# A change to a kernel

A Trainium2 kernel in raw Bass. Each change is traced through the code before it is run; then its result is given, and at the end why.

## The inputs

From the reference program:

~~~python
kernel_name = 'mk_metaformer_d1_conv_nchw1024_r2_adc235'
~~~

The reference program's inputs, by name, type and shape:

~~~text
x: float32 [4, 512, 24, 24]
L0_conv_global_token: float32 [1, 1, 128]
L0_conv_in_proj_w: float32 [512, 128]
L0_conv_conv_w: float32 [256, 4]
L0_conv_conv_b: float32 [256]
L0_conv_x_proj_w: float32 [40, 256]
L0_conv_dt_proj_w: float32 [256, 8]
L0_conv_dt_proj_b: float32 [256]
L0_conv_A_log: float32 [256, 16]
L0_conv_D: float32 [256]
L0_conv_out_proj_w: float32 [128, 256]
L0_ffn_memory_tokens: float32 [256, 128, 512]
L0_ffn_memory_router: float32 [512, 256]
~~~

## The kernel

This version passes the check below. Parts that the changes do not touch are left out, as marked.

~~~python
from contextlib import ExitStack
import concourse.bass as bass
from concourse import mybir
from concourse.bass import ds
F32 = mybir.dt.float32
BF16 = mybir.dt.bfloat16
U32 = mybir.dt.uint32
ACT = mybir.ActivationFunctionType
ALU = mybir.AluOpType
P = 128
BATCH, DIM, HH, WW = 4, 512, 24, 24
Q = DIM // P
HALVES = 2
NS = 16
RANK = 8
TAPS = 4
HIST = TAPS - 1
ROWS = 4
CHUNKS = HH // ROWS
TOK = ROWS * WW
T = TOK * Q
UNITS = CHUNKS * BATCH
SLOT = HIST + T
TOPK = 8
MEM, MT = 256, 128
BC = 2 * NS
PARTS = 3
DTROW = PARTS * BC
XROWS = DTROW + RANK
XP_M = XROWS
NEG_LIMIT = -44.0
EPS_C, EPS_T = 1e-6, 1e-5
LOG_C, LOG_D, LOG_G, LOG_H = 0.34222454, 1.83313539, 0.33814541, 1.75319741 ** 2
POOL_STATES = (3, 5, 7, 9, 11)
NPOOL = len(POOL_STATES)
NDVE = NS - NPOOL
HRING, MRING, CRING = 8, 4, 4
LAG = 3
GRP = 4
STAGES_PER_UNIT = NS + NPOOL
def dve_index(n):
    return sum(1 for m in range(n) if m not in POOL_STATES)
def pool_index(n):
    return POOL_STATES.index(n)
def staged(s):
    return [("B", s + 3)] * (s + 3 in POOL_STATES) + [("C", s + 2)]
def stage_index(kind, n):
    order = [("C", 0), ("C", 1)] + [use for s in range(NS - 2) for use in staged(s)]
    return order.index((kind, n))
def build(nc, x, tok, w_in, conv_w, conv_b, xp_w, dt_w, dt_b, a_log, dvec, op_w, mem, router, out):
    ctx = ExitStack()
    with ctx:
        def sb(name, shape, dt=F32):
            return ctx.enter_context(nc.sbuf_tensor(name, shape, dt))
        def sem(name):
            return ctx.enter_context(nc.semaphore(name))
        X = sb("X", [P, UNITS * T])
        XN = sb("XN", [P, (UNITS + BATCH) * SLOT])
        CAR = sb("CAR", [P, (UNITS + BATCH) * NS * HALVES])
        SCAN = sb("SCAN", [P, (HRING + MRING) * HALVES * T])
        HB = SCAN[:, 0:HRING * HALVES * T].rearrange("p (r h t) -> p r h t", r=HRING, h=HALVES)
        M = SCAN[:, HRING * HALVES * T:].rearrange("p (r h t) -> p r h t", r=MRING, h=HALVES)
        UDT = sb("UDT", [P, 6 * HALVES * T])
        UDTv = UDT[:, :].rearrange("p (k r h t) -> p k r h t", k=3, r=2, h=HALVES)
        U, DT, DTU = (UDTv[:, k] for k in range(3))
        CS = sb("CS", [P, CRING, T])
        BS = sb("BS", [P, 2, T])
        XC = sb("XC", [P, Q, TOK]); SQ = sb("SQ", [P, Q, TOK])
        LNV = sb("LNV", [P, TOK]); RSTD = sb("RSTD", [P, TOK])
        XC2 = sb("XC2", [P, Q, TOK]); SQ2 = sb("SQ2", [P, Q, TOK])
        LNV2 = sb("LNV2", [P, TOK]); RSTD2 = sb("RSTD2", [P, TOK])
        SG = sb("SG", [P, HALVES, T])
        SGZ = sb("SGZ", [P, HALVES, T])
        SE = sb("SE", [P, HALVES, T])
        SR = sb("SR", [P, HALVES, T])
        SS = sb("SS", [P, HALVES, T])
        GZ = sb("GZ", [P, HALVES, T])
        VV = sb("VV", [P, HALVES, T])
        PT = sb("PT", [DTROW, 2, T], BF16)
        PART = sb("PART", [DTROW, T], BF16)
        LESS = sb("LESS", [DTROW, PARTS - 1])
        XDT = sb("XDT", [P, T])
        WT = sb("WT", [P, HALVES, TAPS, P])
        WZT = sb("WZT", [P, HALVES, P])
        XPT = sb("XPT", [P, HALVES, XP_M])
        DTW = sb("DTW", [P, HALVES, P])
        OPT = sb("OPT", [P, HALVES, P])
        DD = sb("DD", [P, HALVES, P])
        IDENT = sb("IDENT", [P, P]); MEANW = sb("MEANW", [P, P])
        SEL = sb("SEL", [DTROW, BC, P], BF16)
        A = sb("A", [P, HALVES, NS]); AE = sb("AE", [P, HALVES, NS])
        CB_ = sb("conv_bias", [P, HALVES]); DV = sb("DV", [P, HALVES])
        CW = sb("CW", [P, HALVES, TAPS])
        EPSC = sb("EPSC", [P, 1]); EPST = sb("EPST", [P, 1])
        LOGB = sb("LOGB", [P, 2])
        RW = sb("RW", [P, Q, MEM])
        WNAT = SCAN[:, 0:512].rearrange("p (k c) -> p k c", k=4)
        WSC = SCAN[:, 512:1536].rearrange("p (k c) -> p k c", k=8)
        OPNAT = SCAN[:, 1536:1792]
        XPNAT = SCAN[0:RANK + BC, 1792:2048]
        DTNAT = SCAN[:, 2048:2048 + 2 * (XROWS + 1)].rearrange("p (k c) -> p k c", k=2)
        TKC = SCAN[:, 2304:2305]
        TU = SCAN[:, 2306:2308]; TSG = SCAN[:, 2308:2310]; TUC = SCAN[:, 2310:2312]
        TL = SCAN[:, 2312:2314]; TR = SCAN[:, 2576:2578]; TS = SCAN[:, 2578:2580]; TDT = SCAN[:, 2314:2316]; TDU = SCAN[:, 2316:2318]
        UB = SCAN[:, 2320:2576].rearrange("p (k c) -> p k c", k=2)
        GR = 16
        G = SCAN[:, 0:GR * DIM].rearrange("p (r d) -> p r d", r=GR)
        WI = UDT[:, 0:BATCH * TOPK * P].rearrange("p (k t) -> p k t", t=P)
# ... lines 109 to 111 left out
        SCO = SCAN[0:BATCH, GR * DIM + 64:GR * DIM + 64 + MEM]
        TOP = SCAN[0:BATCH, GR * DIM + 320:GR * DIM + 328]
        NMX = SCAN[0:BATCH, GR * DIM + 328:GR * DIM + 329]
        WEX = SCAN[0:BATCH, GR * DIM + 336:GR * DIM + 344]
        WSUM = SCAN[0:BATCH, GR * DIM + 344:GR * DIM + 345]
        WRC = SCAN[0:BATCH, GR * DIM + 345:GR * DIM + 346]
        WNM = SCAN[0:BATCH, GR * DIM + 352:GR * DIM + 360]
        WDG = SCAN[0:BATCH, GR * DIM + 360:GR * DIM + 392].rearrange("p (b k) -> p b k", b=BATCH)
        WBC = SCAN[:, GR * DIM + 400:GR * DIM + 432]
        IDX = sb("IDX", [BATCH, TOPK], U32)
        ONE4 = sb("ONE4", [BATCH, P])
        Yp = ctx.enter_context(nc.psum_tensor("Yp", [P, HALVES, 512], F32))
        DA = ctx.enter_context(nc.psum_tensor("DA", [P, HALVES, 512], F32))
        BB = ctx.enter_context(nc.psum_tensor("BB", [P, 512], F32))
        ST = ctx.enter_context(nc.psum_tensor("ST", [P, 512], F32))
        PP = ctx.enter_context(nc.psum_tensor("PP", [P, HALVES, 512], F32))
        STAT = PP[:, 1, 0:TOK]; STAT2 = PP[:, 0, 0:TOK]
        PPT = PP[:, :, 0:T]
        w_loaded = sem("w_loaded"); x0_loaded = sem("x0_loaded"); x_loaded = sem("x_loaded")
        ffn_loaded = sem("ffn_loaded")
        const_ready = sem("const_ready")
        zeroed = sem("zeroed")
# ... lines 134 to 138 left out
        conv_ready = sem("conv_ready"); clamped = sem("clamped"); sg_chain = sem("sg_chain")
# ... lines 140 to 142 left out
        relu_done = sem("relu_done"); sq_e_ready = sem("sq_e_ready"); cr_ready = sem("cr_ready"); r2_ready = sem("r2_ready"); m1_done = sem("m1_done"); dt_ready = sem("dt_ready"); dtu_ready = sem("dtu_ready")
# ... lines 144 to 156 left out
        N_WLOADS = 11
        block = ctx.enter_context(nc.Block())
        def unit_x(j):
            return X[:, ds(j * T, T)].rearrange("p (q t) -> p q t", q=Q)
        def unit_seq(j):
            return XN[:, ds(j * SLOT + HIST, T)]
        def by_row_parity(ap_qt, r1):
            return ap_qt[:, 2 * r1:2 * r1 + 2, :].rearrange("p r (h w) -> p h w r", w=WW)
        def seq_rows(ap_t, r1):
            return ap_t.rearrange("p (h r w s) -> p h r w s", h=ROWS, r=2, w=WW)[:, :, r1]
        def over_q(ap):
            return ap.unsqueeze(1).broadcast_to([P, Q, TOK])
        def over_halves(ap):
            return ap.unsqueeze(1).broadcast_to([P, HALVES, T])
        def positive(eng, s, v):
            if isinstance(v, int) and v <= 0:
                return
            assert isinstance(v, int) or v.min_val > 0
            eng.wait_ge(s, v)
        def run_units(eng, step, first_main=None):
            def unit(J, par, main=True, front=True, back=True, norm=True):
                prev = back
                for s in range(NS):
                    step(J, par, s, main, front, back, prev, norm)
            unit(-2, 0, main=False, front=False, back=False)
            unit(-1, 1, main=False, back=False)
            if first_main:
                first_main()
            unit(0, 0, back=False)
            unit(1, 1)
            with eng.Fori(1, (UNITS - 2) // 2) as i:
                unit(2 * i, 0)
                unit(2 * i + 1, 1)
            unit(UNITS - 2, 0, norm=False)
            unit(UNITS - 1, 1, front=False, norm=False)
            unit(UNITS, 0, main=False, front=False, norm=False)
        @block.sync
        def _(sp):
            xv = x.rearrange("b (p q) (c s) w -> c p b q (s w)", q=Q, s=ROWS)
            ov = out.rearrange("b (p q) (c s) w -> c b p q (s w)", q=Q, s=ROWS)
            Xc = X[:, :].rearrange("p (c b q t) -> p c b q t", c=CHUNKS, b=BATCH, q=Q)
            sp.dma_start(WNAT, w_in.rearrange("(k e) c -> e k c", e=P)).then_inc(w_loaded, 16)
            sp.dma_start(Xc[:, 0, 0], xv[0, :, 0]).then_inc(x0_loaded, 16)
            sp.dma_start(CW[:, :, :], conv_w.rearrange("(k e) t -> e k t", e=P)).then_inc(w_loaded, 16)
            sp.dma_start(OPNAT, op_w).then_inc(w_loaded, 16)
            sp.dma_start(XPNAT, xp_w).then_inc(w_loaded, 16)
            sp.dma_start(CB_[:, :], conv_b.rearrange("(k e) -> e k", e=P), allow_slow_non_contiguous=True).then_inc(w_loaded, 16)
            sp.dma_start(DV[:, :], dvec.rearrange("(k e) -> e k", e=P), allow_slow_non_contiguous=True).then_inc(w_loaded, 16)
            sp.dma_start(AE[:, :, :], a_log.rearrange("(k e) n -> e k n", e=P)).then_inc(w_loaded, 16)
            sp.dma_start(TKC, tok.rearrange("a b c -> c (a b)"), allow_slow_non_contiguous=True).then_inc(w_loaded, 16)
            sp.wait_ge(zeroed, 1)
            sp.dma_start(DTNAT[:, :, DTROW:XROWS],
                         dt_w.rearrange("(k e) r -> e k r", e=P)).then_inc(w_loaded, 16)
            sp.dma_start(DTNAT[:, :, XROWS:XROWS + 1],
                         dt_b.rearrange("(k e r) -> e k r", e=P, r=1), allow_slow_non_contiguous=True).then_inc(w_loaded, 16)
            sp.dma_start(RW[:, :, :], router.rearrange("(p q) m -> p q m", q=Q)).then_inc(w_loaded, 16)
            for b in range(1, BATCH):
                sp.dma_start(Xc[:, 0, b], xv[0, :, b]).then_inc(x_loaded, 16)
            for c in range(1, CHUNKS):
                for b in range(BATCH):
                    sp.dma_start(Xc[:, c, b], xv[c, :, b]).then_inc(x_loaded, 16)
            def store(c, b, j):
                sp.wait_ge(out_ready, j + 1)
                sp.dma_start(ov[ds(c, 1), ds(b, 1)].rearrange("c b p q t -> (c b p) q t"),
                             unit_seq(j).rearrange("p (q t) -> p q t", q=Q)).then_inc(stored, 16)
            with sp.Fori(2, CHUNKS) as c:
                with sp.Fori(0, BATCH) as b:
                    store(c, b, c * BATCH + b)
            sp.wait_ge(idx_ready, 1)
            sp.wait_ge(ysum_done, NS * UNITS)
            for b in range(BATCH):
                if b >= 2:
                    sp.wait_ge(g_used, b - 1)
                for k in range(TOPK):
                    m = sp.value_load(IDX[b:b + 1, k:k + 1], min_val=0, max_val=MEM - 1)
                    sp.dma_start(G[:, (b % 2) * TOPK + k, :],
                                 mem[ds(m, 1)].rearrange("a t d -> (a t) d")).then_inc(g_loaded[b], 16)
            sp.wait_ge(comb_done, BATCH)
            for c in range(2):
                for b in range(BATCH):
                    sp.dma_start(ov[c, b], unit_seq(c * BATCH + b).rearrange("p (q t) -> p q t", q=Q))\
                        .then_inc(stored, 16)
            sp.wait_ge(stored, 16 * UNITS)
        @block.gpsimd
        def _(pool):
# ... lines 242 to 251 left out
            for b in range(BATCH):
                pool.memset(XN[:, b * SLOT:b * SLOT + HIST - 1], 0.0).then_inc(const_ready, 1)
            pool.wait_ge(zeroed, 3)
            pool.affine_select(out=IDENT[:, :], in_=IDENT[:, :], compare_op=ALU.not_equal, fill=1.0,
                               base=0, pattern=[[-1, P]], channel_multiplier=1).then_inc(const_ready, 1)
            for part in range(PARTS):
                if part:
                    pool.wait_ge(zeroed, 3 + part)
                pool.affine_select(out=SEL[:, :, :], in_=SEL[:, :, :], compare_op=ALU.not_equal, fill=1.0,
                                   base=-part * BC, pattern=[[-1, BC], [0, P]],
                                   channel_multiplier=1).then_inc(zeroed if part < PARTS - 1 else const_ready, 1)
            pool.wait_ge(w_loaded, 16 * N_WLOADS)
            for b in range(BATCH):
                pool.tensor_copy(XN[:, b * SLOT + HIST - 1:b * SLOT + HIST], TKC).then_inc(const_ready, 1)
            def step(J, par, s, main, front, back, prev, norm):
                f, k, g, N = J + 1, J - 1, J + 2, NS * J + s
                fp = kp = 1 - par
                if main and (s > 0 or prev) or (s == 0 and prev):
                    n1 = (s - 1) % NS
                    unit1 = J if s else J - 1
                    pool.wait_ge(scan_done, 2 * N)
                    pool.wait_ge(st_copied, STAGES_PER_UNIT * unit1 + stage_index("C", n1) + 1)
                    positive(pool, ysum_done, N - MRING)
                    pool.tensor_tensor(M[:, n1 % MRING], HB[:, n1 % HRING],
                                       over_halves(CS[:, n1 % CRING]), ALU.mult).then_inc(m_ready, 1)
                if main and s + 2 in POOL_STATES:
                    n2 = s + 2
                    pool.wait_ge(st_copied, STAGES_PER_UNIT * J + stage_index("B", n2) + 1)
                    pool.wait_ge(dtu_ready, J + 1)
                    pool.wait_ge(car_saved, 4 * BATCH + 4 * J + (n2 - HRING) // GRP + 1)
                    pool.tensor_tensor(HB[:, n2 % HRING], DTU[:, par], over_halves(BS[:, pool_index(n2) % 2]),
                                       ALU.mult).then_inc(dbu_pool, 1)
                if front and s == 11:
                    pool.wait_ge(sq_e_ready, f + 1)
                    pool.tensor_tensor(SE[:, :, :], SE[:, :, :], SR[:, :, :], ALU.mult).then_inc(cr_ready, 1)
                if back and s == 13:
                    pool.wait_ge(rstd2_ready, k + 1)
                    pool.tensor_tensor(XC2[:, :, :], XC2[:, :, :], over_q(RSTD2[:, :]), ALU.mult)\
                        .then_inc(xh2_done, 1)
                if back and s == 14:
                    pool.wait_ge(xh2_done, k + 1)
                    pool.tensor_tensor(unit_seq(k).rearrange("p (q t) -> p q t", q=Q), XC2[:, :, :], unit_x(k),
                                       ALU.add).then_inc(out_ready, 1)
                if front and s == 13:
                    pool.wait_ge(dt_ready, f + 1)
                    pool.tensor_tensor(DTU[:, fp], DT[:, fp], U[:, fp], ALU.mult).then_inc(dtu_ready, 1)
                if norm and s == 15:
                    pool.wait_ge(rstd_ready, g + 1)
                    for r1 in range(2):
                        pool.tensor_tensor(seq_rows(unit_seq(g), r1), by_row_parity(XC[:, :, :], r1),
                                           by_row_parity(over_q(RSTD[:, :]), r1), ALU.mult).then_inc(xn_part, 1)
                    pool.wait_ge(xn_part, 2 * (g + 1))
                    pool.tensor_copy(XN[:, ds((g + BATCH) * SLOT, HIST)],
                                     XN[:, ds(g * SLOT + T, HIST)]).then_inc(xn_ready, 1)
            run_units(pool, step)
        @block.scalar
        def _(act):
# ... lines 309 to 348 left out
            def decay(J, par, n, N, h):
                positive(act, scan_done, 2 * N - 1 + h)
                act.activation(DA[:, h, 0:T], DT[:, par, h], ACT.Exp, scale=A[:, h, n:n + 1])\
                    .then_inc(da_ready, 1)
            def step(J, par, s, main, front, back, prev, norm):
                f, k, g, N = J + 1, J - 1, J + 2, NS * J + s
                fp = kp = 1 - par
                if main:
                    if s < NS - 1:
# ... lines 358 to 360 left out
                    if s < NS - 1 or front:
                        if n1 == 0:
                            act.wait_ge(dt_ready, unit + 1)
                        decay(unit, upar, n1, N + 1, 0)
                        act.wait_ge(st_ready, STAGES_PER_UNIT * unit + stage_index("C", n1) + 1)
                        positive(act, m_ready, N + 2 - CRING)
                        act.activation(CS[:, n1 % CRING], ST[:, 0:T], ACT.Copy).then_inc(st_copied, 1)
                        decay(unit, upar, n1, N + 1, 1)
                    for n in [n for kind, n in staged(s) if kind == "B"]:
                        act.wait_ge(st_ready, STAGES_PER_UNIT * J + stage_index("B", n) + 1)
                        positive(act, dbu_pool, NPOOL * J + pool_index(n) - 1)
                        act.activation(BS[:, pool_index(n) % 2], ST[:, 0:T], ACT.Copy).then_inc(st_copied, 1)
                if front and s == 3:
                    act.wait_ge(clamped, 2 * f + 2)
                    positive(act, u_ready, f)
                    act.activation(SG[:, :, :], U[:, fp], ACT.Exp, scale=-1.0).then_inc(sg_chain, 1)
                    act.wait_ge(sg_chain, 2 * f + 1)
                    act.activation(SG[:, :, :], SG[:, :, :], ACT.Ln, bias=1.0).then_inc(sg_chain, 1)
                if front and s == 4:
                    act.wait_ge(sg_chain, 2 * f + 2)
                    act.activation(SG[:, :, :], SG[:, :, :], ACT.Exp, scale=-1.0).then_inc(sg_ready, 1)
                if front and s == 5:
# ... lines 383 to 389 left out
                if front and s == 8:
                    act.wait_ge(dtp_ready, f + 1)
                    positive(act, dt_ready, f)
                    act.activation(SE[:, :, :], PPT, ACT.Abs).then_inc(sp_chain, 1)
                    act.activation(DT[:, fp], PPT, ACT.Relu).then_inc(relu_done, 1)
                if front and s == 9:
                    act.wait_ge(sp_chain, 3 * f + 1)
# ... lines 397 to 403 left out
                if back and s == 11:
                    act.wait_ge(xc2_ready, k + 1)
                    act.activation(SQ2[:, :, :], XC2[:, :, :], ACT.Square).then_inc(sq2_ready, 1)
                if front and s == 11:
                    act.wait_ge(cr_ready, f + 1)
                    act.activation(SR[:, :, :], SE[:, :, :], ACT.Square, scale=1.0 / LOG_C).then_inc(r2_ready, 1)
                if front and s == 12:
                    act.wait_ge(r2_ready, 2 * f + 1)
                    act.activation(SS[:, :, :], SR[:, :, :], ACT.Square, bias=LOGB[:, 1:2]).then_inc(r2_ready, 1)
                if back and s == 12:
                    act.wait_ge(var2_ready, k + 1)
                    act.activation(LNV2[:, :], STAT2, ACT.Ln, bias=EPST[:, 0:1]).then_inc(ln2_done, 1)
                    act.wait_ge(ln2_done, k + 1)
                    positive(act, out_ready, k)
                    act.activation(RSTD2[:, :], LNV2[:, :], ACT.Exp, scale=-0.5).then_inc(rstd2_ready, 1)
                if norm and s == 13:
                    act.wait_ge(xc_ready, g + 1)
                    positive(act, var_ready, g)
                    act.activation(SQ[:, :, :], XC[:, :, :], ACT.Square).then_inc(sq_ready, 1)
                if main and s == 13:
                    act.wait_ge(z_clamped, J + 1)
                    positive(act, gz_ready, J)
                    act.activation(SGZ[:, :, :], GZ[:, :, :], ACT.Exp, scale=-1.0).then_inc(sgz_chain, 1)
                if norm and s == 14:
                    act.wait_ge(var_ready, g + 1)
                    act.activation(LNV[:, :], STAT, ACT.Ln, bias=EPSC[:, 0:1]).then_inc(ln_done, 1)
                    act.wait_ge(ln_done, g + 1)
                    positive(act, xn_ready, g)
                    act.activation(RSTD[:, :], LNV[:, :], ACT.Exp, scale=-0.5).then_inc(rstd_ready, 1)
# ... lines 433 to 438 left out
            def first_main():
                act.wait_ge(dt_ready, 1)
                decay(0, 0, 0, 0, 0)
                act.wait_ge(st_ready, 1)
                act.activation(CS[:, 0], ST[:, 0:T], ACT.Copy).then_inc(st_copied, 1)
                decay(0, 0, 0, 0, 1)
# ... lines 445 to 454 left out
        def _(pe):
# ... lines 456 to 482 left out
            last.then_inc(set_pe, 1)
            def spread_b(unit, par, n):
                before = NDVE * unit + dve_index(n)
                positive(pe, dbu_dve, before)
                pe.matmul(BB[:, 0:T], SEL[:, n], PT[:, par], start=True, stop=True).then_inc(b_ready, 1)
            def spread_b_pool(unit, par, n):
                pe.wait_ge(st_copied, STAGES_PER_UNIT * unit + stage_index("B", n))
                pe.matmul(ST[:, 0:T], SEL[:, n], PT[:, par], start=True, stop=True).then_inc(st_ready, 1)
            def spread_c(unit, par, n):
                positive(pe, st_copied, STAGES_PER_UNIT * unit + stage_index("C", n))
                pe.matmul(ST[:, 0:T], SEL[:, NS + n], PT[:, par], start=True, stop=True).then_inc(st_ready, 1)
            def step(J, par, s, main, front, back, prev, norm):
                f, k, g, N = J + 1, J - 1, J + 2, NS * J + s
                fp = kp = 1 - par
                if main:
                    if s + 2 < NS and s + 2 not in POOL_STATES:
                        spread_b(J, par, s + 2)
                    elif s + 2 >= NS and front:
                        spread_b(J + 1, 1 - par, s + 2 - NS)
                if main and s + 3 in POOL_STATES:
                    spread_b_pool(J, par, s + 3)
                if main and s >= LAG or prev and s < LAG:
                    n3 = (s - LAG) % NS
                    pe.wait_ge(m_ready, N - LAG + 1)
# ... lines 507 to 512 left out
                if main and s == 7:
                    for h in range(HALVES):
                        pe.matmul(Yp[:, h, 0:T], DD[:, h], U[:, par, h], start=False, stop=False)
                if front and s < 3:
                    if s == 0:
                        pe.wait_ge(xn_ready, f + 1)
                        positive(pe, relu_done, f)
                        positive(pe, z_clamped, J)
                        positive(pe, ln2_done, k)
                    for m in range(s * 3, min(s * 3 + 3, HALVES * TAPS)):
                        h, tap = m // TAPS, m % TAPS
                        if m == TAPS:
                            pe.wait_ge(ln_done, g)
                        last = pe.matmul(PP[:, h, 0:T], WT[:, h, tap], XN[:, ds(f * SLOT + tap, T)],
                                         start=tap == 0, stop=tap == TAPS - 1)
                        if tap == TAPS - 1:
                            last.then_inc(conv_ready, 1)
                if front and s == 5:
                    pe.wait_ge(u_ready, f + 1)
                    for h in range(HALVES):
                        last = pe.matmul(PP[0:XROWS, 1, 0:T], XPT[:, h], U[:, fp, h], start=h == 0, stop=h == 1)
                    last.then_inc(xp_ready, 1)
                if back and s == 5:
                    pe.wait_ge(v_ready, k + 1)
                    if front:
                        pe.wait_ge(clamped, 2 * f + 1)
# ... lines 539 to 551 left out
                if back and s == 9:
                    pe.wait_ge(x2_ready, k + 1)
                    if front:
                        pe.wait_ge(relu_done, f + 1)
                    for q in range(Q):
                        last = pe.matmul(STAT2, MEANW[:, :], unit_x(k)[:, q], start=q == 0, stop=q == Q - 1)
                    last.then_inc(mean2_ready, 1)
                if main and s == 10:
                    if back:
                        pe.wait_ge(xc2_ready, k + 1)
                    elif front:
                        pe.wait_ge(relu_done, f + 1)
                    for h in range(HALVES):
                        last = pe.matmul(PP[:, h, 0:T], WZT[:, h], unit_seq(J), start=True, stop=True)
                    last.then_inc(z_ready, 1)
                if norm and s == 12:
                    if isinstance(g, int) and g == 0:
                        pe.wait_ge(x0_loaded, 16)
                    else:
                        pe.wait_ge(x_loaded, 16 * (UNITS - 1))
                    if main:
                        pe.wait_ge(z_clamped, J + 1)
                    elif front:
                        pe.wait_ge(relu_done, f + 1)
                    for q in range(Q):
                        last = pe.matmul(STAT, MEANW[:, :], unit_x(g)[:, q], start=q == 0, stop=q == Q - 1)
                    last.then_inc(mean_ready, 1)
                if back and s == 12:
                    if main:
                        pe.wait_ge(z_clamped, J + 1)
                    pe.wait_ge(sq2_ready, k + 1)
                    for q in range(Q):
                        last = pe.matmul(STAT2, MEANW[:, :], SQ2[:, q], start=q == 0, stop=q == Q - 1)
                    last.then_inc(var2_ready, 1)
                if norm and s == 14:
                    pe.wait_ge(sq_ready, g + 1)
                    for q in range(Q):
                        last = pe.matmul(STAT, MEANW[:, :], SQ[:, q], start=q == 0, stop=q == Q - 1)
                    last.then_inc(var_ready, 1)
                if main and s < NS - 2:
                    spread_c(J, par, s + 2)
                elif main and front:
                    spread_c(J + 1, 1 - par, s + 2 - NS)
            def first_main():
                pe.wait_ge(parts_ready, 1)
                spread_b(0, 0, 0)
                spread_c(0, 0, 0)
                spread_c(0, 0, 1)
                spread_b(0, 0, 1)
            run_units(pe, step, first_main)
            X0v = X[:, 0:BATCH * T].rearrange("p (b q t) -> p q b t", b=BATCH, q=Q)[:, :, :, 0]
            pe.wait_ge(out_ready, UNITS)
            for q in range(Q):
                last = pe.matmul(PP[:, 0, 0:4], MEANW[:, :], X0v[:, q], start=q == 0, stop=q == Q - 1)
# ... lines 606 to 627 left out
        def _(dve):
# ... lines 629 to 669 left out
            dve.tensor_copy(CAR[:, NS * HALVES:BATCH * NS * HALVES].rearrange("p (b n) -> p b n", b=BATCH - 1),
                            CAR[:, 0:NS * HALVES].unsqueeze(1).broadcast_to([P, BATCH - 1, NS * HALVES]))\
                .then_inc(car_saved, 4 * BATCH)
            def drive(unit, par, n, N):
                positive(dve, m_ready, N - HRING + 1)
                dve.wait_ge(b_ready, NDVE * unit + dve_index(n) + 1)
                dve.tensor_tensor(HB[:, n % HRING], DTU[:, par], over_halves(BB[:, 0:T]), ALU.mult)\
                    .then_inc(dbu_dve, 1)
            def step(J, par, s, main, front, back, prev, norm):
                f, k, g, N = J + 1, J - 1, J + 2, NS * J + s
                fp = kp = 1 - par
                if back and s == 1:
                    dve.wait_ge(sgz_ready, k + 1)
# ... lines 683 to 686 left out
                    positive(dve, op_ready, k)
                    dve.tensor_tensor(VV[:, :, :], Yp[:, :, 0:T], GZ[:, :, :], ALU.mult).then_inc(v_ready, 1)
                if s % GRP == 1 and (main and s > 1 or prev and s == 1):
                    g = (s // GRP - 1) % GRP
                    unit = J if s > 1 else J - 1
                    dve.wait_ge(scan_done, 2 * (N - 1))
                    dve.tensor_copy(CAR[:, ds((unit + BATCH) * NS * HALVES + g * GRP * HALVES, GRP * HALVES)]
                                    .rearrange("p (n h) -> p n h", h=HALVES),
                                    HB[:, (g % 2) * GRP:(g % 2) * GRP + GRP, :, T - 1]).then_inc(car_saved, 1)
                if main:
                    if s + 1 < NS and s + 1 not in POOL_STATES:
                        drive(J, par, s + 1, N + 1)
# ... lines 699 to 703 left out
                    else:
                        dve.wait_ge(dbu_dve, NDVE * J + dve_index(s) + 1)
                    dve.wait_ge(car_saved, 4 * J + s // GRP + 1)
                    for h in range(HALVES):
                        dve.wait_ge(da_ready, 2 * N + h + 1)
                        dve.tensor_tensor_scan(HB[:, s % HRING, h], DA[:, h, 0:T], HB[:, s % HRING, h],
                                               CAR[:, ds(J * NS * HALVES + s * HALVES + h, 1)],
                                               ALU.mult, ALU.add).then_inc(scan_done, 1)
                if front and s == 2:
                    for h in range(HALVES):
                        dve.wait_ge(conv_ready, 2 * f + h + 1)
                        dve.tensor_scalar(U[:, fp, h], PP[:, h, 0:T], CB_[:, h:h + 1], NEG_LIMIT, ALU.add, ALU.max)\
                            .then_inc(clamped, 1)
                if front and s == 4:
                    dve.wait_ge(clamped, 2 * f + 2)
                    dve.wait_ge(sg_ready, f + 1)
                    dve.tensor_tensor(U[:, fp], U[:, fp], SG[:, :, :], ALU.mult).then_inc(u_ready, 1)
                if front and s == 6:
                    dve.wait_ge(hi_ready, f + 1)
                    dve.scalar_tensor_tensor(out=PP[0:DTROW, 1, 0:T], in0=PART[:, :], scalar=LESS[:, 0:1],
                                             in1=PP[0:DTROW, 1, 0:T], op0=ALU.mult, op1=ALU.add)\
                        .then_inc(res_ready, 1)
                if back and s == 6:
                    dve.wait_ge(op_ready, k + 1)
                    for r1 in range(2):
                        xr = by_row_parity(unit_x(k), r1)
                        last = dve.tensor_tensor(xr, xr, seq_rows(PP[:, 0, 0:T], r1), ALU.add)
                    last.then_inc(x2_ready, 1)
                if front and s == 7:
                    dve.wait_ge(mid_ready, f + 1)
                    dve.scalar_tensor_tensor(out=PT[:, fp], in0=PART[:, :], scalar=LESS[:, 1:2],
                                             in1=PP[0:DTROW, 1, 0:T], op0=ALU.mult, op1=ALU.add)\
# ... lines 736 to 740 left out
                if main and s == 11:
                    dve.wait_ge(z_ready, J + 1)
                    if back:
                        dve.wait_ge(v_ready, k + 1)
                    dve.tensor_scalar(GZ[:, :, :], PPT, NEG_LIMIT, None, ALU.max).then_inc(z_clamped, 1)
                if front and s == 12:
                    dve.wait_ge(r2_ready, 2 * f + 1)
                    dve.scalar_tensor_tensor(out=SE[:, :, :], in0=SR[:, :, :], scalar=LOG_D, in1=SE[:, :, :],
                                             op0=ALU.add, op1=ALU.mult).then_inc(m1_done, 1)
                if norm and s == 12:
                    dve.wait_ge(mean_ready, g + 1)
                    positive(dve, xn_ready, g)
                    dve.tensor_tensor(XC[:, :, :], unit_x(g), over_q(STAT), ALU.subtract).then_inc(xc_ready, 1)
                if front and s == 13:
                    dve.wait_ge(r2_ready, 2 * f + 2)
                    dve.wait_ge(m1_done, 2 * f + 1)
                    dve.scalar_tensor_tensor(out=SE[:, :, :], in0=SS[:, :, :], scalar=LOG_H, in1=SE[:, :, :],
                                             op0=ALU.add, op1=ALU.mult).then_inc(m1_done, 1)
                    dve.wait_ge(relu_done, f + 1)
                    dve.wait_ge(m1_done, 2 * f + 2)
                    dve.tensor_tensor(DT[:, fp], DT[:, fp], SE[:, :, :], ALU.add).then_inc(dt_ready, 1)
            def first_main():
                dve.wait_ge(dtu_ready, 1)
                drive(0, 0, 0, 0)
# ... lines 765 to 799 left out
_NAMES = ["x", "L0_conv_global_token", "L0_conv_in_proj_w", "L0_conv_conv_w", "L0_conv_conv_b",
          "L0_conv_x_proj_w", "L0_conv_dt_proj_w", "L0_conv_dt_proj_b", "L0_conv_A_log", "L0_conv_D",
          "L0_conv_out_proj_w", "L0_ffn_memory_tokens", "L0_ffn_memory_router"]
def kernel(**inputs):
# ... lines 804 to 808 left out
    for name in _NAMES:
        a = np.ascontiguousarray(inputs[name])
        arrays[f"in_{name}"] = a
        args.append(nc.dram_tensor(f"in_{name}", a.shape, mybir.dt.from_np(a.dtype), kind="ExternalInput").ap())
    shape = inputs["x"].shape
    result = nc.dram_tensor("out_0", shape, F32, kind="ExternalOutput").ap()
# ... lines 815 to 818 left out
~~~

## The check

Each version is built for the chip and then run in the instruction-level simulator with its race detector on. The run must end, and the outputs must be finite and agree with the reference within bounds. A version can fail by a data race, a semaphore race, a deadlock, NaN or inf, wrong values, a read of memory that it has not written, or a refusal by the build. The simulator fills memory that was never written with NaN and refuses most reads of bytes that still belong to an earlier tile.

## Change 1, to the kernel above

~~~diff
--- before.py
+++ after.py
@@ -31,7 +31,7 @@
 NEG_LIMIT = -44.0
 EPS_C, EPS_T = 1e-6, 1e-5
 LOG_C, LOG_D, LOG_G, LOG_H = 0.34222454, 1.83313539, 0.33814541, 1.75319741 ** 2
-POOL_STATES = (3, 5, 7, 9, 11)
+POOL_STATES = (3, 5, 7, 9)
 NPOOL = len(POOL_STATES)
 NDVE = NS - NPOOL
 HRING, MRING, CRING = 8, 4, 4
@@ -127,7 +127,8 @@
         PP = ctx.enter_context(nc.psum_tensor("PP", [P, HALVES, 512], F32))
         STAT = PP[:, 1, 0:TOK]; STAT2 = PP[:, 0, 0:TOK]
         PPT = PP[:, :, 0:T]
-        w_loaded = sem("w_loaded"); x0_loaded = sem("x0_loaded"); x_loaded = sem("x_loaded")
+        w_loaded = sem("w_loaded"); x_loaded = sem("x_loaded")
+        x_first = [sem(f"x_first{b}") for b in range(BATCH)]
         ffn_loaded = sem("ffn_loaded")
         const_ready = sem("const_ready")
         zeroed = sem("zeroed")
@@ -174,29 +175,32 @@
             assert isinstance(v, int) or v.min_val > 0
             eng.wait_ge(s, v)
         def run_units(eng, step, first_main=None):
-            def unit(J, par, main=True, front=True, back=True, norm=True):
+            def unit(J, par, main=True, front=True, back=True, conv=True, norm=True):
                 prev = back
                 for s in range(NS):
-                    step(J, par, s, main, front, back, prev, norm)
+                    step(J, par, s, main, front, back, prev, conv, norm)
+            unit(-3, 1, main=False, front=False, back=False, conv=False)
             unit(-2, 0, main=False, front=False, back=False)
             unit(-1, 1, main=False, back=False)
             if first_main:
                 first_main()
             unit(0, 0, back=False)
             unit(1, 1)
-            with eng.Fori(1, (UNITS - 2) // 2) as i:
+            with eng.Fori(1, (UNITS - 4) // 2) as i:
                 unit(2 * i, 0)
                 unit(2 * i + 1, 1)
-            unit(UNITS - 2, 0, norm=False)
-            unit(UNITS - 1, 1, front=False, norm=False)
-            unit(UNITS, 0, main=False, front=False, norm=False)
+            unit(UNITS - 4, 0)
+            unit(UNITS - 3, 1, norm=False)
+            unit(UNITS - 2, 0, conv=False, norm=False)
+            unit(UNITS - 1, 1, front=False, conv=False, norm=False)
+            unit(UNITS, 0, main=False, front=False, conv=False, norm=False)
         @block.sync
         def _(sp):
             xv = x.rearrange("b (p q) (c s) w -> c p b q (s w)", q=Q, s=ROWS)
             ov = out.rearrange("b (p q) (c s) w -> c b p q (s w)", q=Q, s=ROWS)
             Xc = X[:, :].rearrange("p (c b q t) -> p c b q t", c=CHUNKS, b=BATCH, q=Q)
             sp.dma_start(WNAT, w_in.rearrange("(k e) c -> e k c", e=P)).then_inc(w_loaded, 16)
-            sp.dma_start(Xc[:, 0, 0], xv[0, :, 0]).then_inc(x0_loaded, 16)
+            sp.dma_start(Xc[:, 0, 0], xv[0, :, 0]).then_inc(x_first[0], 16)
             sp.dma_start(CW[:, :, :], conv_w.rearrange("(k e) t -> e k t", e=P)).then_inc(w_loaded, 16)
             sp.dma_start(OPNAT, op_w).then_inc(w_loaded, 16)
             sp.dma_start(XPNAT, xp_w).then_inc(w_loaded, 16)
@@ -211,7 +215,7 @@
                          dt_b.rearrange("(k e r) -> e k r", e=P, r=1), allow_slow_non_contiguous=True).then_inc(w_loaded, 16)
             sp.dma_start(RW[:, :, :], router.rearrange("(p q) m -> p q m", q=Q)).then_inc(w_loaded, 16)
             for b in range(1, BATCH):
-                sp.dma_start(Xc[:, 0, b], xv[0, :, b]).then_inc(x_loaded, 16)
+                sp.dma_start(Xc[:, 0, b], xv[0, :, b]).then_inc(x_first[b], 16)
             for c in range(1, CHUNKS):
                 for b in range(BATCH):
                     sp.dma_start(Xc[:, c, b], xv[c, :, b]).then_inc(x_loaded, 16)
@@ -263,8 +267,8 @@
             pool.wait_ge(w_loaded, 16 * N_WLOADS)
             for b in range(BATCH):
                 pool.tensor_copy(XN[:, b * SLOT + HIST - 1:b * SLOT + HIST], TKC).then_inc(const_ready, 1)
-            def step(J, par, s, main, front, back, prev, norm):
-                f, k, g, N = J + 1, J - 1, J + 2, NS * J + s
+            def step(J, par, s, main, front, back, prev, conv, norm):
+                f, k, g, N = J + 1, J - 1, J + 3, NS * J + s
                 fp = kp = 1 - par
                 if main and (s > 0 or prev) or (s == 0 and prev):
                     n1 = (s - 1) % NS
@@ -350,8 +354,8 @@
                 positive(act, scan_done, 2 * N - 1 + h)
                 act.activation(DA[:, h, 0:T], DT[:, par, h], ACT.Exp, scale=A[:, h, n:n + 1])\
                     .then_inc(da_ready, 1)
-            def step(J, par, s, main, front, back, prev, norm):
-                f, k, g, N = J + 1, J - 1, J + 2, NS * J + s
+            def step(J, par, s, main, front, back, prev, conv, norm):
+                f, k, g, N = J + 1, J - 1, J + 3, NS * J + s
                 fp = kp = 1 - par
                 if main:
                     if s < NS - 1:
@@ -370,13 +374,13 @@
                         act.wait_ge(st_ready, STAGES_PER_UNIT * J + stage_index("B", n) + 1)
                         positive(act, dbu_pool, NPOOL * J + pool_index(n) - 1)
                         act.activation(BS[:, pool_index(n) % 2], ST[:, 0:T], ACT.Copy).then_inc(st_copied, 1)
-                if front and s == 3:
+                if front and s == 1:
                     act.wait_ge(clamped, 2 * f + 2)
                     positive(act, u_ready, f)
                     act.activation(SG[:, :, :], U[:, fp], ACT.Exp, scale=-1.0).then_inc(sg_chain, 1)
+                if front and s == 2:
                     act.wait_ge(sg_chain, 2 * f + 1)
                     act.activation(SG[:, :, :], SG[:, :, :], ACT.Ln, bias=1.0).then_inc(sg_chain, 1)
-                if front and s == 4:
                     act.wait_ge(sg_chain, 2 * f + 2)
                     act.activation(SG[:, :, :], SG[:, :, :], ACT.Exp, scale=-1.0).then_inc(sg_ready, 1)
                 if front and s == 5:
@@ -404,10 +408,9 @@
                 if back and s == 11:
                     act.wait_ge(xc2_ready, k + 1)
                     act.activation(SQ2[:, :, :], XC2[:, :, :], ACT.Square).then_inc(sq2_ready, 1)
-                if front and s == 11:
+                if front and s == 12:
                     act.wait_ge(cr_ready, f + 1)
                     act.activation(SR[:, :, :], SE[:, :, :], ACT.Square, scale=1.0 / LOG_C).then_inc(r2_ready, 1)
-                if front and s == 12:
                     act.wait_ge(r2_ready, 2 * f + 1)
                     act.activation(SS[:, :, :], SR[:, :, :], ACT.Square, bias=LOGB[:, 1:2]).then_inc(r2_ready, 1)
                 if back and s == 12:
@@ -416,7 +419,7 @@
                     act.wait_ge(ln2_done, k + 1)
                     positive(act, out_ready, k)
                     act.activation(RSTD2[:, :], LNV2[:, :], ACT.Exp, scale=-0.5).then_inc(rstd2_ready, 1)
-                if norm and s == 13:
+                if norm and s == 11:
                     act.wait_ge(xc_ready, g + 1)
                     positive(act, var_ready, g)
                     act.activation(SQ[:, :, :], XC[:, :, :], ACT.Square).then_inc(sq_ready, 1)
@@ -424,7 +427,7 @@
                     act.wait_ge(z_clamped, J + 1)
                     positive(act, gz_ready, J)
                     act.activation(SGZ[:, :, :], GZ[:, :, :], ACT.Exp, scale=-1.0).then_inc(sgz_chain, 1)
-                if norm and s == 14:
+                if norm and s == 12:
                     act.wait_ge(var_ready, g + 1)
                     act.activation(LNV[:, :], STAT, ACT.Ln, bias=EPSC[:, 0:1]).then_inc(ln_done, 1)
                     act.wait_ge(ln_done, g + 1)
@@ -491,16 +494,14 @@
             def spread_c(unit, par, n):
                 positive(pe, st_copied, STAGES_PER_UNIT * unit + stage_index("C", n))
                 pe.matmul(ST[:, 0:T], SEL[:, NS + n], PT[:, par], start=True, stop=True).then_inc(st_ready, 1)
-            def step(J, par, s, main, front, back, prev, norm):
-                f, k, g, N = J + 1, J - 1, J + 2, NS * J + s
+            def step(J, par, s, main, front, back, prev, conv, norm):
+                f, k, g, N = J + 1, J - 1, J + 3, NS * J + s
                 fp = kp = 1 - par
                 if main:
                     if s + 2 < NS and s + 2 not in POOL_STATES:
                         spread_b(J, par, s + 2)
                     elif s + 2 >= NS and front:
                         spread_b(J + 1, 1 - par, s + 2 - NS)
-                if main and s + 3 in POOL_STATES:
-                    spread_b_pool(J, par, s + 3)
                 if main and s >= LAG or prev and s < LAG:
                     n3 = (s - LAG) % NS
                     pe.wait_ge(m_ready, N - LAG + 1)
@@ -513,26 +514,12 @@
                 if main and s == 7:
                     for h in range(HALVES):
                         pe.matmul(Yp[:, h, 0:T], DD[:, h], U[:, par, h], start=False, stop=False)
-                if front and s < 3:
-                    if s == 0:
-                        pe.wait_ge(xn_ready, f + 1)
-                        positive(pe, relu_done, f)
-                        positive(pe, z_clamped, J)
-                        positive(pe, ln2_done, k)
-                    for m in range(s * 3, min(s * 3 + 3, HALVES * TAPS)):
-                        h, tap = m // TAPS, m % TAPS
-                        if m == TAPS:
-                            pe.wait_ge(ln_done, g)
-                        last = pe.matmul(PP[:, h, 0:T], WT[:, h, tap], XN[:, ds(f * SLOT + tap, T)],
-                                         start=tap == 0, stop=tap == TAPS - 1)
-                        if tap == TAPS - 1:
-                            last.then_inc(conv_ready, 1)
-                if front and s == 5:
+                if front and s == 4:
                     pe.wait_ge(u_ready, f + 1)
                     for h in range(HALVES):
                         last = pe.matmul(PP[0:XROWS, 1, 0:T], XPT[:, h], U[:, fp, h], start=h == 0, stop=h == 1)
                     last.then_inc(xp_ready, 1)
-                if back and s == 5:
+                if back and s == 4:
                     pe.wait_ge(v_ready, k + 1)
                     if front:
                         pe.wait_ge(clamped, 2 * f + 1)
@@ -561,18 +548,19 @@
                         pe.wait_ge(xc2_ready, k + 1)
                     elif front:
                         pe.wait_ge(relu_done, f + 1)
+                    if norm:
+                        pe.wait_ge(xc_ready, g + 1)
                     for h in range(HALVES):
                         last = pe.matmul(PP[:, h, 0:T], WZT[:, h], unit_seq(J), start=True, stop=True)
                     last.then_inc(z_ready, 1)
-                if norm and s == 12:
-                    if isinstance(g, int) and g == 0:
-                        pe.wait_ge(x0_loaded, 16)
+                if norm and s == 9:
+                    if isinstance(g, int) and g < BATCH:
+                        pe.wait_ge(x_first[g], 16)
                     else:
-                        pe.wait_ge(x_loaded, 16 * (UNITS - 1))
-                    if main:
-                        pe.wait_ge(z_clamped, J + 1)
-                    elif front:
+                        pe.wait_ge(x_loaded, 16 * (UNITS - BATCH))
+                    if front:
                         pe.wait_ge(relu_done, f + 1)
+                    positive(pe, ln_done, g)
                     for q in range(Q):
                         last = pe.matmul(STAT, MEANW[:, :], unit_x(g)[:, q], start=q == 0, stop=q == Q - 1)
                     last.then_inc(mean_ready, 1)
@@ -583,11 +571,35 @@
                     for q in range(Q):
                         last = pe.matmul(STAT2, MEANW[:, :], SQ2[:, q], start=q == 0, stop=q == Q - 1)
                     last.then_inc(var2_ready, 1)
-                if norm and s == 14:
+                if norm and s == 12:
+                    if main:
+                        pe.wait_ge(z_clamped, J + 1)
                     pe.wait_ge(sq_ready, g + 1)
                     for q in range(Q):
                         last = pe.matmul(STAT, MEANW[:, :], SQ[:, q], start=q == 0, stop=q == Q - 1)
                     last.then_inc(var_ready, 1)
+                if conv and s >= 13:
+                    if s == 13:
+                        pe.wait_ge(xn_ready, J + 3)
+                        if back:
+                            pe.wait_ge(ln2_done, k + 1)
+                        elif main:
+                            pe.wait_ge(z_clamped, J + 1)
+                        elif front:
+                            pe.wait_ge(relu_done, f + 1)
+                    for m in range((s - 13) * 3, min((s - 13) * 3 + 3, HALVES * TAPS)):
+                        h, tap = m // TAPS, m % TAPS
+                        if m == TAPS:
+                            if norm:
+                                pe.wait_ge(ln_done, g + 1)
+                            else:
+                                pe.wait_ge(z_clamped, J + 1)
+                        last = pe.matmul(PP[:, h, 0:T], WT[:, h, tap], XN[:, ds((J + 2) * SLOT + tap, T)],
+                                         start=tap == 0, stop=tap == TAPS - 1)
+                        if tap == TAPS - 1:
+                            last.then_inc(conv_ready, 1)
+                if main and s + 3 in POOL_STATES:
+                    spread_b_pool(J, par, s + 3)
                 if main and s < NS - 2:
                     spread_c(J, par, s + 2)
                 elif main and front:
@@ -675,8 +687,8 @@
                 dve.wait_ge(b_ready, NDVE * unit + dve_index(n) + 1)
                 dve.tensor_tensor(HB[:, n % HRING], DTU[:, par], over_halves(BB[:, 0:T]), ALU.mult)\
                     .then_inc(dbu_dve, 1)
-            def step(J, par, s, main, front, back, prev, norm):
-                f, k, g, N = J + 1, J - 1, J + 2, NS * J + s
+            def step(J, par, s, main, front, back, prev, conv, norm):
+                f, k, g, N = J + 1, J - 1, J + 3, NS * J + s
                 fp = kp = 1 - par
                 if back and s == 1:
                     dve.wait_ge(sgz_ready, k + 1)
@@ -687,12 +699,12 @@
                     positive(dve, op_ready, k)
                     dve.tensor_tensor(VV[:, :, :], Yp[:, :, 0:T], GZ[:, :, :], ALU.mult).then_inc(v_ready, 1)
                 if s % GRP == 1 and (main and s > 1 or prev and s == 1):
-                    g = (s // GRP - 1) % GRP
+                    grp = (s // GRP - 1) % GRP
                     unit = J if s > 1 else J - 1
                     dve.wait_ge(scan_done, 2 * (N - 1))
-                    dve.tensor_copy(CAR[:, ds((unit + BATCH) * NS * HALVES + g * GRP * HALVES, GRP * HALVES)]
+                    dve.tensor_copy(CAR[:, ds((unit + BATCH) * NS * HALVES + grp * GRP * HALVES, GRP * HALVES)]
                                     .rearrange("p (n h) -> p n h", h=HALVES),
-                                    HB[:, (g % 2) * GRP:(g % 2) * GRP + GRP, :, T - 1]).then_inc(car_saved, 1)
+                                    HB[:, (grp % 2) * GRP:(grp % 2) * GRP + GRP, :, T - 1]).then_inc(car_saved, 1)
                 if main:
                     if s + 1 < NS and s + 1 not in POOL_STATES:
                         drive(J, par, s + 1, N + 1)
@@ -709,27 +721,27 @@
                         dve.tensor_tensor_scan(HB[:, s % HRING, h], DA[:, h, 0:T], HB[:, s % HRING, h],
                                                CAR[:, ds(J * NS * HALVES + s * HALVES + h, 1)],
                                                ALU.mult, ALU.add).then_inc(scan_done, 1)
-                if front and s == 2:
+                if front and s == 0:
                     for h in range(HALVES):
                         dve.wait_ge(conv_ready, 2 * f + h + 1)
                         dve.tensor_scalar(U[:, fp, h], PP[:, h, 0:T], CB_[:, h:h + 1], NEG_LIMIT, ALU.add, ALU.max)\
                             .then_inc(clamped, 1)
-                if front and s == 4:
+                if front and s == 3:
                     dve.wait_ge(clamped, 2 * f + 2)
                     dve.wait_ge(sg_ready, f + 1)
                     dve.tensor_tensor(U[:, fp], U[:, fp], SG[:, :, :], ALU.mult).then_inc(u_ready, 1)
-                if front and s == 6:
+                if front and s == 5:
                     dve.wait_ge(hi_ready, f + 1)
                     dve.scalar_tensor_tensor(out=PP[0:DTROW, 1, 0:T], in0=PART[:, :], scalar=LESS[:, 0:1],
                                              in1=PP[0:DTROW, 1, 0:T], op0=ALU.mult, op1=ALU.add)\
                         .then_inc(res_ready, 1)
-                if back and s == 6:
+                if back and s == 5:
                     dve.wait_ge(op_ready, k + 1)
                     for r1 in range(2):
                         xr = by_row_parity(unit_x(k), r1)
                         last = dve.tensor_tensor(xr, xr, seq_rows(PP[:, 0, 0:T], r1), ALU.add)
                     last.then_inc(x2_ready, 1)
-                if front and s == 7:
+                if front and s == 6:
                     dve.wait_ge(mid_ready, f + 1)
                     dve.scalar_tensor_tensor(out=PT[:, fp], in0=PART[:, :], scalar=LESS[:, 1:2],
                                              in1=PP[0:DTROW, 1, 0:T], op0=ALU.mult, op1=ALU.add)\
@@ -747,7 +759,7 @@
                     dve.wait_ge(r2_ready, 2 * f + 1)
                     dve.scalar_tensor_tensor(out=SE[:, :, :], in0=SR[:, :, :], scalar=LOG_D, in1=SE[:, :, :],
                                              op0=ALU.add, op1=ALU.mult).then_inc(m1_done, 1)
-                if norm and s == 12:
+                if norm and s == 9:
                     dve.wait_ge(mean_ready, g + 1)
                     positive(dve, xn_ready, g)
                     dve.tensor_tensor(XC[:, :, :], unit_x(g), over_q(STAT), ALU.subtract).then_inc(xc_ready, 1)
~~~

### Trace

1. Inventory, in diff order.
- `POOL_STATES` drops 11: NPOOL 4, NDVE 12, STAGES_PER_UNIT 20.
- `x0_loaded` becomes four `x_first[b]`; `x_loaded` now counts only chunks 1 to 5.
- `run_units` gains a `conv` flag, a unit -3 and other tail units.
- Every `step` has g = J+3.
- ACT: the SG chain moves to s 1 and 2, SR to 12, SQ to 11, LNV/RSTD to 12.
- PE: `spread_b_pool` goes to the end of the step; the conv goes to s 13-15 of the unit before; xp and op go to s 4; mean goes to s 9; var goes to s 12; z gains a wait on `xc_ready`.
- DVE: `g` becomes `grp` in the CAR copy; clamp at 0, U*SG at 3, residues at 5 and 6, x2 at 5, XC at 9.
- Buffers involved: PP banks 0 and 1, U, XC, SQ, RSTD, XN, BS, HB.

2. Unit coverage, UNITS = 24.
Fori i = 1..9 gives J = 2..19, then 20, 21, 22, 23, 24. Norm runs for J = -3..20, so g = 0..23. Conv runs for J = -2..21, so units 0..23. Front runs for J = -1..22, so f = 0..23. Each unit gets each stage once. In unit -3 only the norm branches are live; `prev` is false, so no expression with negative N is used.

3. Do the state counts agree after 11 leaves the pool?
The stage order holds 2 + 14 + 4 = 20 entries. PE issues B s+3 and then C s+2 in a step; ACT copies C s+1, then B s+3, then C s+2 in the next step: the same sequence. dve_index(11) = 7, drives run 10, 11, 12, and `spread_b(J, par, 11)` at s = 9 waits for `dbu_dve` 12J+7. Drive 11 writes HB slot 3 after `m_ready` N-7, which is state 3's product. BS slots alternate 0,1,0,1 per unit with four states, and `NPOOL * J + pool_index(n) - 1` is exactly the consumption two uses back. Counts agree.

4. Input loads.
`x_loaded` receives 5 * 4 = 20 increments of 16, and the wait is 16 * (24 - 4) = 320, the full total. The first units J = -3..0 are integers with g = 0..3 and use `x_first[g]`; J = 1 has g = 4. No partial count of overlapping DMAs is trusted.

5. PP bank 1, middle unit (front, back, main, norm all true).
- Clamp reads it at s 0; xp overwrites it after `u_ready` f+1, which follows both clamps on DVE.
- The dt matmul is left out; its readers end at `relu_done` f+1.
- Mean at s 9 waits on `relu_done` and `ln_done` g.
- z at s 10 waits on the new `xc_ready` g+1, so XC has read STAT.
- var at s 12 waits on `z_clamped` J+1 and `sq_ready`.
- Conv tap m = 4 waits on `ln_done` g+1.
- The next clamp waits on `conv_ready`.
Every reader is waited for before the next writer.

6. PP bank 0, same unit.
Op waits on `clamped` 2f+1; x2 reads it; mean2 waits on `x2_ready` and `relu_done`; z waits on `xc2_ready`; var2 waits on `z_clamped`; conv waits on `ln2_done` k+1. The conv group spans s 13-14 with no other PP matmul between its taps in bank 0, so its accumulation bits survive.

7. Do the edges leave a bank open?
J = -2: no front, back or main; conv waits on `xn_ready` 1 and, at m = 4, `ln_done` 2. J = -1: `relu_done` 1 for bank 0, `ln_done` 3 for bank 1. J = 0: `z_clamped` 1. J = 21: norm is off, var is absent, and m = 4 waits on `z_clamped` 22, the last bank 1 reader. J = 22: no conv or norm; z is guarded by `xc2_ready`, and mean2 had waited on `relu_done`. J = 23: op takes bank 0 after `v_ready` 23; the DVE step waits on `sgz_ready` 23, whose ACT chain starts at s 13 of J = 22, behind LNV2 at s 12. The Trainium skill's TensorE page states that matmuls start and complete in program order, and the PSUM page that ScalarE's queue is strict FIFO. Closed for the printed users.

8. Is U overwritten too soon?
The clamp at J s 0 writes the slot of unit J-1. DD for unit J-1 reads it on PE at s 7 of J-1, before the conv whose `conv_ready` the clamp awaits. `spread` and xp reads are earlier still. SG is guarded by `u_ready` f.

9. XN, XC, SQ, RSTD.
Conv for unit J+2 waits on `xn_ready` J+3, which Pool supplies at s 15 of J-1. XC waits on `xn_ready` g, SQ on `var_ready` g, RSTD on `xn_ready` g: each is one consumer round behind. The output add writes slot k only after unit k's conv and z. In DVE, `g` used to be overwritten at s = 9, where the XC block now stands; `grp` removes that collision.

10. Does a cycle form?
ACT at step s needs scans of step s, and DVE issues those before its end-of-step waits, so DVE may wait on ACT events of the same step.
- SG ends at ACT 2; U*SG is at DVE 3; PE 4 then proceeds.
- PE 4 holds back B7, but `u_ready` needs only ACT up to 2 and DVE up to 3.
- hi is at ACT 5 and DVE waits at the end of 5.
- mid is in left-out ACT lines: a step 6 fits the DVE wait at 6, while step 7 would need scan 7 and close a cycle. The line cannot be read.
- The left-out PE dt lines likewise would matter if they stood at s = 6, ahead of B9, and waited for the PT write: ACT copies B9 before its step-6 front work.
- ACT 12 waits for var2 and var; PE 12 waits only on ACT 11 and DVE 11.
- PE 13 waits on ACT 12, and PE 14 likewise through `ln_done`.
- DVE's clamp at J s 0 waits on PE J-1 s 15, which needs nothing from DVE J s 0.
The printed lines show no cycle.

11. SR and r2 both at ACT 12: `cr_ready` comes from Pool 11, whose inputs come from ACT before 11. DVE waits `r2_ready` 2f+1 after scan 12, which is all that ACT's decays need. No loop there. Increments on `r2_ready` and `sg_chain` all come from ACT in order.

12. Weighing. The riskiest new access is the mean matmul into PP bank 1 at s 9, just before z writes the same bank; `pe.wait_ge(xc_ready, g + 1)` closes it, and conv's bank 1 is closed by `ln_done` g+1. The remaining doubt is a deadlock through the left-out positions of mid and dt. The forecast is a pass.

Verdict before the run: it passes the check (chance of passing: 82 in 100).

### Result

The version passed the check.

## Why change 1 passed

A near version failed with a data race:

~~~text
PsumBankConflict: PSUM bank conflict (core 0): DVE READ(PP) and the earlier Activation READ(PP) both use PSUM bank 7, partitions 0-31, and nothing orders them: the earlier instruction is Activation instruction #89 and engine DVE is only synchronized with Activation instructions through #87.
Prior Instruction I-1899 : ACT Activation out=[dt.float32@UDT_set+2304:[[4608, 128], [1, 768]]] in=[dt.float32@PP_set:[[1024, 128], [512, 2], [1, 384]], 0, 1, 0] func=ActivationFunctionType.Relu  update:S[relu_done]++1
[cut]
~~~

From that version to this one:

~~~diff
--- before.py
+++ after.py
@@ -700,10 +700,10 @@
                     dve.tensor_tensor(VV[:, :, :], Yp[:, :, 0:T], GZ[:, :, :], ALU.mult).then_inc(v_ready, 1)
                 if s % GRP == 1 and (main and s > 1 or prev and s == 1):
-                    g = (s // GRP - 1) % GRP
+                    grp = (s // GRP - 1) % GRP
                     unit = J if s > 1 else J - 1
                     dve.wait_ge(scan_done, 2 * (N - 1))
-                    dve.tensor_copy(CAR[:, ds((unit + BATCH) * NS * HALVES + g * GRP * HALVES, GRP * HALVES)]
+                    dve.tensor_copy(CAR[:, ds((unit + BATCH) * NS * HALVES + grp * GRP * HALVES, GRP * HALVES)]
                                     .rearrange("p (n h) -> p n h", h=HALVES),
-                                    HB[:, (g % 2) * GRP:(g % 2) * GRP + GRP, :, T - 1]).then_inc(car_saved, 1)
+                                    HB[:, (grp % 2) * GRP:(grp % 2) * GRP + GRP, :, T - 1]).then_inc(car_saved, 1)
                 if main:
                     if s + 1 < NS and s + 1 not in POOL_STATES:
~~~

The place most easily broken is the DVE subtract that now runs at s = 9 and reads `STAT`, half 1 of PP. Its order after ACT's Relu of `PPT` at s = 8 comes through PE. The mean matmul waits `relu_done` f+1 and raises `mean_ready`, and DVE waits `mean_ready` g+1 with g = J+3.

That holds only while `g` keeps its value. The CAR copy runs at s = 1, 5, 9 and 13, above the subtract in the same `step`. In the near version it assigns `g = (s // GRP - 1) % GRP`, which is 1 at s = 9. The wait becomes `mean_ready` 2, already met in the first main unit, and the operand becomes `unit_x(1)`. Nothing then orders DVE behind the Relu. The message fits: ACT's Relu over both PP halves is #89, while DVE is synchronized only through #87. The DVE read is likely this subtract, since the message does not print it. Here `grp` leaves `g` alone.

The deciding rule is Python's rebinding of a local, from the code. That two engines' reads of one bank and quadrant conflict is stated by both the message and the Trainium skill's PSUM page. In the kernel before the change the same rebinding was harmless: the subtract stood at s = 12, where the copy does not run.

On a chip. No chip run of this version is shown, and a pass in the simulator leaves that open.

The trace in hindsight. The forecast was right. Step 9 decided it: it named `g` overwritten at s = 9 and `grp` as what removes that; step 12 ranked another access as riskiest.

Step 8 is false in "`spread` and xp reads are earlier still": the spread matmuls read `SEL` and `PT`, not U.

Step 10 is false in "PE 12 waits only on ACT 11 and DVE 11". At s = 12 `spread_b` of state 14 waits `dbu_dve` 12J+10, met by drive 13, which DVE issues in step 12; PE also waits `m_ready` N-2 from Pool. No cycle follows.

Where hi, mid and dt stand, and step 11's inputs of `cr_ready`, rested on left-out lines; the pass settles the deadlock doubt for the simulator only.

To carry over. When a block moves to another step of a shared `step` function, check that every local it uses, such as `g`, is not reassigned by an earlier branch live at the new step, since a wait on a wrong index can already be met.
